# A change to a kernel

A Trainium2 kernel in raw Bass. Each change is traced through the code before it is run; then its result is given, and at the end why.

## The inputs

The reference program's inputs, by name, type and shape:

~~~text
L0_attn_a_x: float32 [1, 2048, 128]
L0_attn_a_Wq: float32 [128, 128]
L0_attn_a_bq: float32 [128]
L0_attn_a_Wk: float32 [128, 128]
L0_attn_a_bk: float32 [128]
L0_attn_a_Wv: float32 [128, 128]
L0_attn_a_bv: float32 [128]
L0_attn_a_Wp: float32 [128, 128]
L0_attn_a_bp: float32 [128]
L0_attn_b_W_qkv: float32 [128, 384]
L0_attn_b_b_qkv: float32 [384]
L0_attn_b_W_out: float32 [128, 128]
L0_attn_b_b_out: float32 [128]
L0_ffn_W_r: float32 [128, 128]
L0_ffn_W_k: float32 [128, 128]
L0_ffn_W_v: float32 [128, 128]
L0_ffn_mu_r: float32 [128]
L0_ffn_mu_k: float32 [128]
~~~

## The kernel

This version passes the check below. Parts that the changes do not touch are left out, as marked.

~~~python
from contextlib import ExitStack
import numpy as np
import concourse.bass as bass
from concourse import mybir
F32 = mybir.dt.float32
BF16 = mybir.dt.bfloat16
ALU = mybir.AluOpType
ACT = mybir.ActivationFunctionType
AX_X = mybir.AxisListType.X
P = 128
S = 2048
H, HD = 16, 8
TILES = S // P
CHUNK = 512
CHUNKS = S // CHUNK
TPC = CHUNK // P
HG = 4
GROUPS = H // HG
UNITS = GROUPS * CHUNKS
STEPS = TILES
ROWS = HG * TPC
KC = S // CHUNK
LEAD = 4
LAG = 2
RING = 4
VW = HD + 1
STRIP = 32
PARTS_Q = (0, 0, 1, 0, 2, 1)
PARTS_K = (0, 1, 0, 2, 0, 1)
MROW = 64
SCALE = float(1.0 / np.sqrt(HD))
EPS = 1e-5
ROPE_BASE = 10000.0
(BQ, BK, BQ_SWAP, BK_SWAP, MU_R, MU_K, BV, BP, B_OUT, B_QKV) = range(10)
N_COLS = 6
N_ROWS = 12
def build(nc, x_in, wq, bq, wk, bk, wv, bv, wp, bp, w_qkv, b_qkv, w_out, b_out,
          w_r, w_k, w_v, mu_r, mu_k, cos_t, sin_t, zero_rows, out):
    with ExitStack() as ctx:
        def sb(name, shape, dt):
            return ctx.enter_context(nc.sbuf_tensor(name, shape, dt))
        def sem(name):
            return ctx.enter_context(nc.semaphore(name))
        psum = ctx.enter_context(nc.psum_tensor("psum", [P, 8, CHUNK], F32))
        x = sb("x", [P, TILES, P], F32)
        xnT = sb("xnT", [P, 1 + S], F32)
        attn = sb("attn", [P, TILES, P], F32)
# ... lines 48 to 51 left out
        probs = sb("probs", [P, RING, HG * CHUNK], F32)
# ... lines 53 to 56 left out
        def in_probs(slot, half):
            return probs[:, slot, half * 2 * CHUNK:(half + 1) * 2 * CHUNK].rearrange("p (b t) -> p b t", b=2)
# ... lines 59 to 67 left out
        relu = in_probs(1, 1)
        act2 = in_probs(2, 0)
        qkv = kst[:].bitcast(F32)[:, 0:TILES * 3 * P].rearrange("p (n e) -> p n e", n=TILES)
        prod = probs[:, 0:3, :]
        hs = qflat.bitcast(F32)[:, 0:TILES * H * H].rearrange("p (n e) -> p n e", n=TILES)
        he = qflat.bitcast(F32)[:, TILES * H * H:2 * TILES * H * H].rearrange("p (n e) -> p n e", n=TILES)
        ctx_raw = probs[:, 3, :].rearrange("p (n e) -> p n e", n=TILES)
        hmax = sb("hmax", [P, TPC * H], F32)
        hden = sb("hden", [P, TPC * H], F32)
        hrden = sb("hrden", [P, TPC * H], F32)
        wa = sb("wa", [P, 4, P], F32)
        wsw = sb("wsw", [P, 2, P], F32)
        wqkv = sb("wqkv", [P, 3 * P], F32)
# ... lines 81 to 87 left out
        ident = sb("ident", [P, P], F32)
# ... lines 89 to 95 left out
        mpart = sb("mpart", [P, ROWS * KC], F32)
# ... lines 97 to 100 left out
        scratch = [nc.dram_tensor("k_scratch", (3, P, S), BF16, kind="Internal").ap(),
                   nc.dram_tensor("q_scratch", (3, P, S), BF16, kind="Internal").ap()]
# ... lines 103 to 114 left out
        dve_step = sem("dve_step")
# ... lines 116 to 131 left out
        sm_ready = sem("sm_ready")
        sm_free = sem("sm_free")
        st_ready = sem("st_ready")
        exp_done = sem("exp_done")
# ... lines 136 to 140 left out
        o_done = sem("o_done")
        max_step = sem("max_step")
        max_turned = sem("max_turned")
        max_copied = sem("max_copied")
        qkv_ready = sem("qkv_ready")
        qkv_copied = sem("qkv_copied")
        hs_ready = sem("hs_ready")
        he_ready = sem("he_ready")
        ctx_ready = sem("ctx_ready")
        xb_ready = sem("xb_ready")
        op_ready = sem("op_ready")
        x_new = sem("x_new")
        mixed = sem("mixed")
# ... lines 154 to 159 left out
        MSTEPS = 6
        def turn_bank(c):
            return psum[:, c % 2, :]
        def proj_bank(n):
            return psum[:, 2 + n % 2, :]
        def swap_bank(n):
            return psum[:, 4 + n % 2, :]
        def out_bank(c):
            return psum[:, 6 + c % 2, :]
        def qkv_bank(n):
            return psum[:, 2 + n % 4, 0:3 * P]
        def st_bank(pair, jj):
            return psum[:, 2 * pair + jj, :]
        def st_pair(pair):
            return psum[:, 2 * pair:2 * pair + 2, :]
        def sm_bank(kc):
            return psum[:, 4 + kc % 2, :]
        acc = psum[:, 6, :]
        misc = psum[:, 7, :]
        misc_b = misc.bitcast(BF16)
        misc_o = misc.rearrange("p (q j e) -> p q j e", q=TPC, j=HG)
        def k_cols(unit, j, first, n):
            return kst[:, bass.ds(((unit // CHUNKS) % 2) * (HG * S) + (j * S + first), n)]
        def q_cols(unit, j, first, n):
            return qflat[:, bass.ds(((unit // CHUNKS) % 2) * (HG * S) + (unit % CHUNKS) * CHUNK + (j * S + first), n)]
        def max_row(unit, t):
            return (unit + 1, t + LEAD) if t < STEPS - LEAD else (unit + 2, t + LEAD - STEPS)
        def attention_units(eng, body):
            body(0, True, True, False)
            with eng.Fori(1, UNITS - 2) as unit:
                body(unit, True, True, True)
            body(UNITS - 2, True, False, True)
            body(UNITS - 1, False, False, True)
        block = ctx.enter_context(nc.Block())
        @block.sync
        def _(sp):
            for c in range(CHUNKS):
                src = x_in[c * CHUNK:(c + 1) * CHUNK, :].rearrange("(n p) d -> p n d", p=P)
                sp.dma_start(x[:, c * TPC:(c + 1) * TPC, :], src).then_inc(x_loaded, 16)
            for i, w in enumerate((wq, wk, wv, wp)):
                sp.dma_start(wa[:, i, :], w).then_inc(w_loaded, 16)
            sp.dma_start(wqkv[:], w_qkv).then_inc(w_loaded, 16)
            sp.dma_start(wout[:], w_out).then_inc(w_loaded, 16)
            for i, w in enumerate((w_r, w_k, w_v)):
                sp.dma_start(wf_in[:, i, :], w).then_inc(w_loaded, 16)
            sp.dma_start(cos, cos_t).then_inc(trig_loaded, 16)
            sp.dma_start(sin, sin_t).then_inc(trig_loaded, 16)
            for n in range(2 * CHUNKS):
                c, kq = n // 2, n % 2
                sp.wait_ge(lo_ready, n + 1)
                cs = slice(c * CHUNK, (c + 1) * CHUNK)
                sp.dma_start(scratch[kq][:, :, cs].rearrange("s p t -> p s t"),
                             parts[kq][:, :, cs]).then_inc(scratch_written, 16)
            sp.wait_ge(scratch_written, 2 * CHUNKS * 16)
            sp.wait_ge(zeroed, 1)
            for g in range(GROUPS):
                half = g % 2
                if g >= 2:
                    sp.wait_ge(exp_done, 2 + 2 * STEPS * CHUNKS * (g - 1))
                heads = slice(g * HG * HD, (g + 1) * HG * HD)
                kdst = kst[:].rearrange("p (a j t) -> p a j t", a=2, j=HG)
                for slot in range(len(PARTS_K)):
                    at = slice(HD * slot, HD * slot + HD)
                    sp.dma_start(kdst[at, half], scratch[0][PARTS_K[slot], heads, :].rearrange(
                        "(j d) t -> d j t", j=HG)).then_inc(stack_loading, 16)
                    sp.dma_start(qst[at, half].rearrange("p j c t -> p j (c t)"),
                                 scratch[1][PARTS_Q[slot], heads, :].rearrange(
                                     "(j d) t -> d j t", j=HG)).then_inc(stack_loading, 16)
                sp.dma_start(qst[MROW:MROW + 3, half].rearrange("p j c t -> p (j c t)").bitcast(F32),
                             zero_rows).then_inc(stack_loading, 16)
                sp.wait_ge(stack_loading, 13 * 16 * (g + 1))
                sp.sem_inc(stacks_ready, 1)
            for c in range(CHUNKS):
                sp.wait_ge(x_new, 3 * CHUNKS + c + 1)
                dst = out[c * CHUNK:(c + 1) * CHUNK, :].rearrange("(n p) d -> p n d", p=P)
                sp.dma_start(dst, x[:, c * TPC:(c + 1) * TPC, :]).then_inc(stored, 16)
            sp.wait_ge(stored, 16 * CHUNKS)
        @block.gpsimd
        def _(pool):
            def row(slot, src):
                pool.dma_start(rows[0:1, slot, :], src).then_inc(rows_loaded, 16)
# ... lines 241 to 272 left out
        def _(act):
# ... lines 274 to 283 left out
            def layer_norm(layer):
                act.wait_ge(var_ready, layer + 1)
                act.activation(std[:], veps[:], ACT.Sqrt).then_inc(std_ready, 1)
                for c in range(CHUNKS):
                    copy_turned(CHUNKS * (layer + (layer + 1) // 2) + c, c)
            def copy_turned(n, c):
                act.wait_ge(turned, n + 1)
                act.copy(xnT[:, 1 + c * CHUNK:1 + (c + 1) * CHUNK], turn_bank(c)).then_inc(turned_copied, 1)
            def split():
                for n in range(2 * CHUNKS + 1):
                    if n < 2 * CHUNKS:
                        c, kq = n // 2, n % 2
                        act.wait_ge(comb_ready, n + 1)
                        act.copy(parts[kq][:, 0, c * CHUNK:(c + 1) * CHUNK], comb[:, n % 2, :]).then_inc(hi_ready, 1)
                    if n >= 1:
                        c, kq = (n - 1) // 2, (n - 1) % 2
# ... lines 300 to 302 left out
            def copy_max(unit, half):
                act.wait_ge(max_turned, unit * 2 + (half + 1))
                act.copy(qst[MROW:MROW + 3, bass.ds((unit // CHUNKS) % 2, 1), 2 * half:2 * half + 2,
                             bass.ds(unit % CHUNKS, 1), :],
                         misc_b[MROW:MROW + 3, :].rearrange("p (a j c t) -> p a j c t", a=1, j=2, c=1)
                         ).then_inc(max_copied, 1)
            def unit_body(unit, has_next, has_second, has_before):
                for t in range(STEPS):
                    for pair in range(2):
                        act.wait_ge(st_ready, unit * 2 * STEPS + (2 * t + pair + 1))
                        if pair == 0:
                            act.wait_ge(pv_done, unit * STEPS + (t + 1))
                        act.activation(probs[:, t % RING, pair * 2 * CHUNK:(pair + 1) * 2 * CHUNK],
                                       st_pair(pair).rearrange("p a t -> p (a t)"),
                                       ACT.Exp, scale=SCALE).then_inc(exp_done, 1)
                    if t == 0 and has_before:
                        act.wait_ge(pv_done, unit * STEPS + RING)
                        act.copy(o_unit[:], acc).then_inc(o_copied, 1)
                    if has_next and t in (STEPS - 3, STEPS - 2):
                        copy_max(unit + 1, t - (STEPS - 3))
            def finish_attention(c0):
                for c in range(CHUNKS):
                    copy_turned(c0 + c, c)
            def ffn(f):
                for c in range(CHUNKS):
                    n = CHUNKS * f + c
                    act.wait_ge(rk_ready, n + 1)
                    if c >= 2:
                        act.wait_ge(x_new, CHUNKS * (2 * f + 1) + c - 1)
                        act.wait_ge(kv_ready, n - 1)
                    act.activation(gate[:, c % 2, :], proj_bank(c), ACT.Sigmoid).then_inc(gate_ready, 1)
                    act.activation(relu[:, c % 2, :], swap_bank(c), ACT.Relu).then_inc(relu_ready, 1)
                    act.wait_ge(relu_ready, n + 1)
                    act.activation(act2[:, c % 2, :], relu[:, c % 2, :], ACT.Square).then_inc(act_ready, 1)
            def head_attention():
                for c in range(CHUNKS + 1):
                    for i in range(TPC if c < CHUNKS else 0):
                        n = TPC * c + i
                        act.wait_ge(qkv_ready, n + 1)
                        act.copy(qkv[:, n, :], qkv_bank(n)).then_inc(qkv_copied, 1)
                for c in range(CHUNKS):
                    act.wait_ge(hs_ready, c + 1)
                    act.activation(he[:, c * TPC:(c + 1) * TPC, :], hs[:, c * TPC:(c + 1) * TPC, :],
                                   ACT.Exp, scale=SCALE).then_inc(he_ready, 1)
# ... lines 347 to 363 left out
        def _(dve):
            steps = [0]
            def step(ins):
                steps[0] += 1
                ins.then_inc(dve_step, 1)
                return steps[0]
# ... lines 370 to 384 left out
            def layer_norm(layer):
                for n in range(TILES):
                    if n % TPC == 0:
                        if layer == 0:
                            dve.wait_ge(x_loaded, 16 * CHUNKS)
                        else:
                            dve.wait_ge(x_new, CHUNKS * (layer - 1) + n // TPC + 1)
                    done = step(dve.bn_stats(stats[:, n, :], x[:, n, :]))
                dve.wait_ge(dve_step, done)
                for n in range(TILES):
                    done = step(dve.bn_aggr(mv[:, n, :], stats[:, n, :]))
                dve.wait_ge(dve_step, done)
                dve.tensor_scalar(veps[:], mv[:, :, 1], EPS, None, ALU.add).then_inc(var_ready, 1)
                dve.wait_ge(std_ready, layer + 1)
                done = step(dve.reciprocal(rstd[:], std[:]))
                dve.wait_ge(dve_step, done)
                for n in range(TILES):
                    last = dve.tensor_scalar(xn[:, n, :], x[:, n, :], mv[:, n, 0:1], rstd[:, n:n + 1],
                                             ALU.subtract, ALU.mult)
                    if n % TPC == TPC - 1:
                        last.then_inc(xn_ready, 1)
            def projections():
# ... lines 407 to 432 left out
                def low(n):
                    c, kq = n // 2, n % 2
                    dve.wait_ge(mid_ready, n + 1)
                    dve.tensor_tensor(parts[kq][:, 2, c * CHUNK:(c + 1) * CHUNK], resid[:, n % 2, :],
                                      parts[kq][:, 1, c * CHUNK:(c + 1) * CHUNK], ALU.subtract).then_inc(lo_ready, 1)
                dve.wait_ge(trig_loaded, 32)
                for n in range(2 * CHUNKS + 2):
# ... lines 440 to 445 left out
                    if n % 2 == 1 and n < 2 * CHUNKS:
# ... lines 447 to 449 left out
                        for i in range(TPC):
                            last = dve.tensor_tensor(
                                v_dst[:, TPC * c + i, :, :, 0:HD],
                                out_bank(c)[:, i * P:(i + 1) * P].rearrange("p (g j d) -> p g j d", g=GROUPS, j=HG),
                                bcast[:, 0, :].rearrange("p (g j d) -> p g j d", g=GROUPS, j=HG), ALU.add)
                        last.then_inc(v_used, 1)
            def take_max(unit, r, kc):
                dve.wait_ge(sm_ready, unit * ROWS * KC + (KC * r + kc + 1))
                if r == 0 and kc == 0 and not (isinstance(unit, int) and unit == 0):
                    dve.wait_ge(max_step, unit * MSTEPS - (MSTEPS - 1))
                dve.tensor_reduce(mpart[:, KC * r + kc:KC * r + kc + 1], sm_bank(kc), AX_X,
                                  ALU.max).then_inc(sm_free, 1)
            def max_parts(unit, i):
                def wait_step(k):
                    dve.wait_ge(max_step, unit * MSTEPS + k)
                if i == 0:
                    dve.wait_ge(sm_free, unit * ROWS * KC + (ROWS * KC + 2))
                    dve.tensor_reduce(nmax[:], mpart[:].rearrange("p (r k) -> p r k", k=KC), AX_X, ALU.max,
                                      negate=True).then_inc(max_step, 1)
                if i == 1:
                    wait_step(1)
                    dve.tensor_copy(nmax_p[:, :, 0], nmax[:]).then_inc(max_step, 1)
                if i == 2:
                    wait_step(2)
                    dve.tensor_tensor(nmax_r[:, 0, :], nmax[:], nmax_p[:, :, 0], ALU.subtract).then_inc(max_step, 1)
                if i == 3:
                    wait_step(3)
                    dve.tensor_copy(nmax_p[:, :, 1], nmax_r[:, 0, :]).then_inc(max_step, 1)
                if i == 4:
                    wait_step(4)
                    dve.tensor_tensor(nmax_r[:, 1, :], nmax_r[:, 0, :], nmax_p[:, :, 1],
                                      ALU.subtract).then_inc(max_step, 1)
                if i == 5:
                    wait_step(5)
                    dve.tensor_copy(nmax_p[:, :, 2], nmax_r[:, 1, :]).then_inc(max_step, 1)
            def norm_recip(unit):
                dve.wait_ge(o_turned, unit + 1)
                dve.reciprocal(rden[:].rearrange("p (q j e) -> p q j e", q=TPC, e=1),
                               misc_o[:, :, :, HD:VW]).then_inc(rden_ready, 1)
            def norm_mul(unit):
                dve.wait_ge(rden_ready, unit + 1)
                dve.tensor_tensor(
                    attn[:, bass.ds((unit % CHUNKS) * TPC, TPC), bass.ds((unit // CHUNKS) * (HG * HD), HG * HD)
                         ].rearrange("p q (j d) -> p q j d", j=HG),
                    misc_o[:, :, :, 0:HD],
                    rden[:].rearrange("p (q j e) -> p q j e", q=TPC, e=1).to_broadcast([P, TPC, HG, HD]),
                    ALU.mult).then_inc(o_done, 1)
            def unit_body(unit, has_next, has_second, has_before):
                for t in range(STEPS):
                    there = has_next if t < STEPS - LEAD else has_second
                    for kc in range(KC):
                        if there:
                            v, r = max_row(unit, t)
                            take_max(v, r, kc)
                        if has_before and t == 2 and kc == 2:
                            norm_recip(unit - 1)
                        if has_before and t == 2 and kc == 3:
                            norm_mul(unit - 1)
                        k = (t - (STEPS - LEAD)) * KC + kc + 1
                        if has_next and 0 <= k < MSTEPS:
                            max_parts(unit + 1, k)
            def attention():
                for r in range(ROWS):
                    for kc in range(KC):
                        take_max(0, r, kc)
                for i in range(MSTEPS):
                    max_parts(0, i)
                for r in range(LEAD):
                    for kc in range(KC):
                        take_max(1, r, kc)
                attention_units(dve, unit_body)
                norm_recip(UNITS - 1)
                norm_mul(UNITS - 1)
            def head_attention():
                head = qkv[:].rearrange("p n (h e) -> p n h e", h=H)
                shape = [P, H, H, HD]
                done = {}
                def products(i, kind, n):
                    buf = i % 3
                    if i >= 3:
                        dve.wait_ge(dve_step, done["sum", i - 3])
                    if kind == "qk":
                        dve.wait_ge(qkv_copied, n + 1)
                        q = head[:, n, :, 0:HD].unsqueeze(2).to_broadcast(shape)
                        k = head[:, n, :, HD:2 * HD].unsqueeze(1).to_broadcast(shape)
                        dst = prod[:, buf, :].rearrange("p (h g d) -> p h g d", h=H, g=H)
                    else:
                        if n % TPC == 0:
                            dve.wait_ge(he_ready, n // TPC + 1)
                        q = he[:, n, :].rearrange("p (h g) -> p h g", h=H).unsqueeze(2).to_broadcast([P, H, HD, H])
                        k = head[:, n, :, 2 * HD:3 * HD].rearrange("p g d -> p d g").unsqueeze(1).to_broadcast(
                            [P, H, HD, H])
                        dst = prod[:, buf, :].rearrange("p (h d g) -> p h d g", h=H, d=HD)
                    done["product", i] = step(dve.tensor_tensor(dst, q, k, ALU.mult))
                def sums(i, kind, n):
                    dve.wait_ge(dve_step, done["product", i])
                    if kind == "qk":
                        done["sum", i] = step(dve.tensor_reduce(
                            hs[:, n, :], prod[:, i % 3, :].rearrange("p (s d) -> p s d", d=HD), AX_X, ALU.add))
                    else:
                        done["sum", i] = step(dve.tensor_reduce(
                            ctx_raw[:, n, :], prod[:, i % 3, :].rearrange("p (s g) -> p s g", g=H), AX_X, ALU.add))
                def after(i, kind, n):
                    if n % TPC != TPC - 1:
                        return
                    c = n // TPC
                    tiles = slice(c * TPC, (c + 1) * TPC)
                    if kind == "qk":
                        dve.wait_ge(dve_step, done["sum", i])
                        sc = hs[:, tiles, :].rearrange("p n (h g) -> p (n h) g", h=H)
                        got = step(dve.tensor_reduce(hmax[:], sc, AX_X, ALU.max))
                        dve.wait_ge(dve_step, got)
                        dve.tensor_tensor(sc, sc, hmax[:].unsqueeze(2).to_broadcast([P, TPC * H, H]),
                                          ALU.subtract).then_inc(hs_ready, 1)
                        dve.wait_ge(hs_ready, c + 1)
                    else:
                        got = step(dve.tensor_reduce(hden[:], he[:, tiles, :].rearrange(
                            "p n (h g) -> p (n h) g", h=H), AX_X, ALU.add))
                        dve.wait_ge(dve_step, got)
                        got = step(dve.reciprocal(hrden[:], hden[:]))
                        dve.wait_ge(dve_step, got)
                        got = step(dve.tensor_tensor(
                            attn[:, tiles, :].rearrange("p n (h d) -> p (n h) d", h=H),
                            ctx_raw[:, tiles, :].rearrange("p n (h d) -> p (n h) d", h=H),
                            hrden[:].unsqueeze(2).to_broadcast([P, TPC * H, HD]), ALU.mult))
                        dve.wait_ge(dve_step, got)
                        dve.sem_inc(ctx_ready, 1)
                items = []
                for c in range(CHUNKS + 1):
                    if c < CHUNKS:
                        items += [("qk", TPC * c + i) for i in range(TPC)]
                    if c >= 1:
                        items += [("pv", TPC * (c - 1) + i) for i in range(TPC)]
                for i in range(len(items) + 1):
                    if i < len(items):
                        products(i, *items[i])
                    if i >= 1:
                        sums(i - 1, *items[i - 1])
                        after(i - 1, *items[i - 1])
            def output_projection(a):
                dve.wait_ge(xb_ready, a + 1)
                for c in range(CHUNKS):
                    dve.wait_ge(op_ready, CHUNKS * a + c + 1)
                    xc = x[:, c * TPC:(c + 1) * TPC, :].rearrange("p n d -> p (n d)")
                    dve.tensor_tensor(xc, out_bank(c), xc, ALU.add).then_inc(x_new, 1)
            def ffn(a):
                layer = 2 * a + 1
                def mixes(c):
                    dve.wait_ge(turned_copied, CHUNKS * (3 * a + 2) + c + 1)
                    if c >= 2:
                        dve.wait_ge(rk_ready, CHUNKS * a + c - 1)
                    cur = xnT[:, 1 + c * CHUNK:1 + (c + 1) * CHUNK]
                    prev = xnT[:, c * CHUNK:(c + 1) * CHUNK]
                    dve.tensor_scalar(ffn_r[:, c % 2, :], cur, cols[:, MU_R:MU_R + 1], None, ALU.mult)
                    done = step(dve.tensor_scalar(ffn_k[:, c % 2, :], cur, cols[:, MU_K:MU_K + 1], None, ALU.mult))
                    dve.wait_ge(dve_step, done)
                    dve.scalar_tensor_tensor(out=ffn_r[:, c % 2, :], in0=prev, scalar=omu[:, 0:1],
                                             in1=ffn_r[:, c % 2, :], op0=ALU.mult, op1=ALU.add)
                    dve.scalar_tensor_tensor(out=ffn_k[:, c % 2, :], in0=prev, scalar=omu[:, 1:2],
                                             in1=ffn_k[:, c % 2, :], op0=ALU.mult, op1=ALU.add).then_inc(mixed, 1)
                def gated(c):
                    dve.wait_ge(kv_ready, CHUNKS * a + c + 1)
                    dve.wait_ge(gate_ready, CHUNKS * a + c + 1)
                    done = step(dve.tensor_tensor(gate[:, c % 2, :], out_bank(c), gate[:, c % 2, :], ALU.mult))
                    dve.wait_ge(dve_step, done)
                    xc = x[:, c * TPC:(c + 1) * TPC, :].rearrange("p n d -> p (n d)")
                    dve.tensor_tensor(xc, gate[:, c % 2, :], xc, ALU.add).then_inc(x_new, 1)
                for c in range(CHUNKS + 1):
                    if c < CHUNKS:
                        mixes(c)
                    if c >= 1:
                        gated(c - 1)
# ... lines 622 to 634 left out
        def _(pe):
# ... lines 636 to 649 left out
            def turn(tile_of, n, c):
                if c >= 2:
                    pe.wait_ge(turned_copied, n - 1)
                for i in range(TPC):
                    last = pe.transpose(turn_bank(c)[:, i * P:(i + 1) * P], tile_of(TPC * c + i), ident[:])
                last.then_inc(turned, 1)
            def layer_norm(layer):
                for c in range(CHUNKS):
                    pe.wait_ge(xn_ready, CHUNKS * layer + c + 1)
                    turn(lambda i: xn[:, i, :], CHUNKS * (layer + (layer + 1) // 2) + c, c)
            def projections():
# ... lines 661 to 664 left out
                for c in range(CHUNKS):
                    pe.wait_ge(turned_copied, c + 1)
                    xc = xnT[:, 1 + c * CHUNK:1 + (c + 1) * CHUNK]
                    for kq in range(2):
# ... lines 669 to 672 left out
                        pe.matmul(swap_bank(n), wsw[:, 1 - kq, :], xc, start=True,
                                  stop=True).then_inc(proj_ready, 1)
                    if c >= 2:
                        pe.wait_ge(v_used, c - 1)
                    for i in range(TPC):
                        last = pe.matmul(out_bank(c)[:, i * P:(i + 1) * P], xc[:, i * P:(i + 1) * P], w_v,
                                         start=True, stop=True)
                    last.then_inc(v_ready, 1)
            def max_scores(unit, r, kc):
                j, qt = r // TPC, r % TPC
                pe.wait_ge(sm_free, unit * ROWS * KC + (KC * r + kc + 1))
                pe.matmul(sm_bank(kc), q_cols(unit, j, qt * P, P), k_cols(unit, j, kc * CHUNK, CHUNK),
                          start=True, stop=True).then_inc(sm_ready, 1)
            def scores(unit, t, pair):
                pe.wait_ge(exp_done, unit * 2 * STEPS + (2 * t + pair + 1))
                for jj in range(2):
                    j = 2 * pair + jj
                    last = pe.matmul(st_bank(pair, jj), k_cols(unit, j, t * P, P), q_cols(unit, j, 0, CHUNK),
                                     start=True, stop=True)
                last.then_inc(st_ready, 1)
            def product_v(unit, t):
                if t == 0:
                    pe.wait_ge(v_unit_ready, unit + 1)
                pe.wait_ge(exp_done, unit * 2 * STEPS + (2 * t + 2 + 2))
                for j in range(HG):
                    last = pe.matmul(acc[STRIP * j:STRIP * (j + 1), :], v_unit[:, t, j, :],
                                     probs[:, t % RING, j * CHUNK:(j + 1) * CHUNK],
                                     start=(t == 0), stop=(t == STEPS - 1))
                last.then_inc(pv_done, 1)
            def turn_output(unit):
                pe.wait_ge(o_copied, unit + 1)
                pe.wait_ge(o_done, unit + 1)
                for q in range(TPC):
                    last = pe.transpose(misc[:, q * P:(q + 1) * P], o_unit[:, q * P:(q + 1) * P], ident[:])
                last.then_inc(o_turned, 1)
            def turn_max(unit, half):
                if half == 0:
                    pe.wait_ge(max_step, unit * MSTEPS + MSTEPS)
                    pe.wait_ge(o_done, 1 if isinstance(unit, int) and unit < 2 else unit)
                else:
                    pe.wait_ge(max_copied, unit * 2 + 1)
                for i in range(ROWS // 2):
                    last = pe.transpose(misc_b[MROW:MROW + 3, i * P:(i + 1) * P],
                                        nmax_p[:, half * (ROWS // 2) + i, :], ident_b[:])
                last.then_inc(max_turned, 1)
            def unit_body(unit, has_next, has_second, has_before):
                pe.wait_ge(max_copied, unit * 2 + 2)
                for t in range(STEPS):
                    there = has_next if t < STEPS - LEAD else has_second
                    v, r = max_row(unit, t)
                    last_step = t == STEPS - 1
                    if t == STEPS - LEAD and has_second:
                        pe.wait_ge(stacks_ready, (unit + 2) // CHUNKS + 1)
                    scores(unit, t, 0)
                    if there:
                        max_scores(v, r, 0)
                    if last_step:
                        product_v(unit, t - LAG)
                    elif there:
                        max_scores(v, r, 1)
                    scores(unit, t, 1)
                    if last_step:
                        if there:
                            max_scores(v, r, 1)
                        product_v(unit, t - 1)
                    if there:
                        max_scores(v, r, 2)
                        max_scores(v, r, 3)
                    if t == 2 and has_before:
                        turn_output(unit - 1)
                    if has_next and t in (STEPS - 3, STEPS - 2):
                        turn_max(unit + 1, t - (STEPS - 3))
                    if last_step:
                        product_v(unit, t)
                    elif t >= LAG:
                        product_v(unit, t - LAG)
            def attention():
                pe.wait_ge(stacks_ready, 1)
                for r in range(ROWS):
                    for kc in range(KC):
                        max_scores(0, r, kc)
                for r in range(LEAD):
                    for kc in range(KC):
                        max_scores(1, r, kc)
                    if r == 1:
                        turn_max(0, 0)
                turn_max(0, 1)
                attention_units(pe, unit_body)
                turn_output(UNITS - 1)
            def head_qkv():
                for n in range(TILES):
                    pe.wait_ge(turned_copied, 3 * CHUNKS + n // TPC + 1)
                    if n >= 4:
                        pe.wait_ge(qkv_copied, n - 3)
                    first = 1 + n * P
                    pe.matmul(qkv_bank(n), xnT[:, first:first + P], wqkv[:], start=True, stop=False)
                    pe.matmul(qkv_bank(n), ones_row[:], rows[0:1, B_QKV:N_ROWS, :].rearrange("p k d -> p (k d)"),
                              start=False, stop=True).then_inc(qkv_ready, 1)
            def output_projection(a):
                if a == 0:
                    pe.wait_ge(o_done, UNITS + 1)
                for c in range(CHUNKS):
                    if a == 1:
                        pe.wait_ge(ctx_ready, c + 1)
                    turn(lambda i: attn[:, i, :], CHUNKS * (3 * a + 1) + c, c)
                for c in range(CHUNKS):
                    pe.wait_ge(turned_copied, CHUNKS * (3 * a + 1) + c + 1)
                    if c >= 2:
                        pe.wait_ge(x_new, CHUNKS * 2 * a + c - 1)
                    for i in range(TPC):
                        first = 1 + (TPC * c + i) * P
                        last = pe.matmul(out_bank(c)[:, i * P:(i + 1) * P], xnT[:, first:first + P],
                                         (wa[:, 3, :], wout[:])[a], start=True, stop=True)
                    last.then_inc(op_ready, 1)
            def ffn(a):
                def gates(c):
                    pe.wait_ge(mixed, CHUNKS * a + c + 1)
                    if c >= 2:
                        pe.wait_ge(relu_ready, CHUNKS * a + c - 1)
                    for i in range(TPC):
                        pe.matmul(proj_bank(c)[:, i * P:(i + 1) * P], ffn_r[:, c % 2, i * P:(i + 1) * P],
                                  wfT[:, 0, :], start=True, stop=True)
                    pe.matmul(swap_bank(c), wfT[:, 1, :], ffn_k[:, c % 2, :], start=True,
                              stop=True).then_inc(rk_ready, 1)
                def values(c):
                    pe.wait_ge(act_ready, CHUNKS * a + c + 1)
                    if c >= 2:
                        pe.wait_ge(x_new, CHUNKS * (2 * a + 1) + c - 1)
                    for i in range(TPC):
                        last = pe.matmul(out_bank(c)[:, i * P:(i + 1) * P], act2[:, c % 2, i * P:(i + 1) * P],
                                         wfT[:, 2, :], start=True, stop=True)
                    last.then_inc(kv_ready, 1)
                for c in range(CHUNKS + 1):
                    if c < CHUNKS:
                        gates(c)
                    if c >= 1:
                        values(c - 1)
# ... lines 810 to 812 left out
            attention()
            output_projection(0)
            layer_norm(1)
            ffn(0)
            layer_norm(2)
            head_qkv()
            output_projection(1)
            layer_norm(3)
            ffn(1)
def rope_tables():
    inv_freq = (np.float32(1.0) / np.float32(ROPE_BASE) ** (np.arange(0, HD, 2, dtype=np.float32) / np.float32(HD)))
    freqs = np.arange(S, dtype=np.float32)[:, None] * inv_freq.astype(np.float32)
    cos = np.repeat(np.cos(freqs), 2, axis=-1).T
    sin = np.repeat(np.sin(freqs), 2, axis=-1).T
    sign = np.where(np.arange(HD) % 2 == 0, np.float32(-1.0), np.float32(1.0))[:, None]
    return (np.ascontiguousarray(np.tile(cos, (H, 1)).astype(np.float32)),
            np.ascontiguousarray(np.tile(sin * sign, (H, 1)).astype(np.float32)))
COS, SIN = rope_tables()
ZERO_ROWS = np.zeros((3, HG * S // 2), np.float32)
_INS = ['L0_attn_a_x', 'L0_attn_a_Wq', 'L0_attn_a_bq', 'L0_attn_a_Wk', 'L0_attn_a_bk', 'L0_attn_a_Wv',
# ... lines 833 to 835 left out
def kernel(**inputs):
# ... lines 837 to 843 left out
    for name, a in named.items():
        arrays[f"in_{name}"] = a
        args.append(nc.dram_tensor(f"in_{name}", a.shape, mybir.dt.from_np(a.dtype), kind="ExternalInput").ap())
    args.append(nc.dram_tensor("out_x", (S, P), F32, kind="ExternalOutput").ap())
# ... lines 848 to 851 left out
~~~

## The check

Each version is built for the chip and then run in the instruction-level simulator with its race detector on. The run must end, and the outputs must be finite and agree with the reference within bounds. A version can fail by a data race, a semaphore race, a deadlock, NaN or inf, wrong values, a read of memory that it has not written, or a refusal by the build. The simulator fills memory that was never written with NaN and refuses most reads of bytes that still belong to an earlier tile.

## Change 1, to the kernel above

~~~diff
--- before.py
+++ after.py
@@ -19,7 +19,8 @@
 UNITS = GROUPS * CHUNKS
 STEPS = TILES
 ROWS = HG * TPC
-KC = S // CHUNK
+KC = 2
+KW = S // KC
 LEAD = 4
 LAG = 2
 RING = 4
@@ -71,7 +72,7 @@
         prod = probs[:, 0:3, :]
         hs = qflat.bitcast(F32)[:, 0:TILES * H * H].rearrange("p (n e) -> p n e", n=TILES)
         he = qflat.bitcast(F32)[:, TILES * H * H:2 * TILES * H * H].rearrange("p (n e) -> p n e", n=TILES)
-        ctx_raw = probs[:, 3, :].rearrange("p (n e) -> p n e", n=TILES)
+        ctx_raw = probs[:, 3, 0:CHUNK].rearrange("p (n e) -> p n e", n=TPC)
         hmax = sb("hmax", [P, TPC * H], F32)
         hden = sb("hden", [P, TPC * H], F32)
         hrden = sb("hrden", [P, TPC * H], F32)
@@ -144,6 +145,8 @@
         max_copied = sem("max_copied")
         qkv_ready = sem("qkv_ready")
         qkv_copied = sem("qkv_copied")
+        prod_ready = sem("prod_ready")
+        prod_summed = sem("prod_summed")
         hs_ready = sem("hs_ready")
         he_ready = sem("he_ready")
         ctx_ready = sem("ctx_ready")
@@ -168,12 +171,20 @@
             return psum[:, 6 + c % 2, :]
         def qkv_bank(n):
             return psum[:, 2 + n % 4, 0:3 * P]
-        def st_bank(pair, jj):
-            return psum[:, 2 * pair + jj, :]
-        def st_pair(pair):
-            return psum[:, 2 * pair:2 * pair + 2, :]
-        def sm_bank(kc):
-            return psum[:, 4 + kc % 2, :]
+        def hs_banks(c):
+            return psum[:, 2 + 2 * (c % 2):4 + 2 * (c % 2), :].rearrange("p b t -> p (b t)")
+        items = []
+        for c in range(CHUNKS + 1):
+            if c < CHUNKS:
+                items += [("qk", TPC * c + i) for i in range(TPC)]
+            if c >= 1:
+                items += [("pv", TPC * (c - 1) + i) for i in range(TPC)]
+        def summed_by_dve(kind, n):
+            return kind == "pv" and n // TPC == CHUNKS - 1
+        def st_bank(j):
+            return psum[:, j % 2, :]
+        def sm_banks(kc):
+            return psum[:, 2 + 2 * kc:4 + 2 * kc, :].rearrange("p b t -> p (b t)")
         acc = psum[:, 6, :]
         misc = psum[:, 7, :]
         misc_b = misc.bitcast(BF16)
@@ -215,7 +226,7 @@
             for g in range(GROUPS):
                 half = g % 2
                 if g >= 2:
-                    sp.wait_ge(exp_done, 2 + 2 * STEPS * CHUNKS * (g - 1))
+                    sp.wait_ge(exp_done, 2 + HG * STEPS * CHUNKS * (g - 1))
                 heads = slice(g * HG * HD, (g + 1) * HG * HD)
                 kdst = kst[:].rearrange("p (a j t) -> p a j t", a=2, j=HG)
                 for slot in range(len(PARTS_K)):
@@ -308,12 +319,11 @@
                          ).then_inc(max_copied, 1)
             def unit_body(unit, has_next, has_second, has_before):
                 for t in range(STEPS):
-                    for pair in range(2):
-                        act.wait_ge(st_ready, unit * 2 * STEPS + (2 * t + pair + 1))
-                        if pair == 0:
+                    for j in range(HG):
+                        act.wait_ge(st_ready, unit * HG * STEPS + (HG * t + j + 1))
+                        if j == 0:
                             act.wait_ge(pv_done, unit * STEPS + (t + 1))
-                        act.activation(probs[:, t % RING, pair * 2 * CHUNK:(pair + 1) * 2 * CHUNK],
-                                       st_pair(pair).rearrange("p a t -> p (a t)"),
+                        act.activation(probs[:, t % RING, j * CHUNK:(j + 1) * CHUNK], st_bank(j),
                                        ACT.Exp, scale=SCALE).then_inc(exp_done, 1)
                     if t == 0 and has_before:
                         act.wait_ge(pv_done, unit * STEPS + RING)
@@ -457,7 +467,7 @@
                 dve.wait_ge(sm_ready, unit * ROWS * KC + (KC * r + kc + 1))
                 if r == 0 and kc == 0 and not (isinstance(unit, int) and unit == 0):
                     dve.wait_ge(max_step, unit * MSTEPS - (MSTEPS - 1))
-                dve.tensor_reduce(mpart[:, KC * r + kc:KC * r + kc + 1], sm_bank(kc), AX_X,
+                dve.tensor_reduce(mpart[:, KC * r + kc:KC * r + kc + 1], sm_banks(kc), AX_X,
                                   ALU.max).then_inc(sm_free, 1)
             def max_parts(unit, i):
                 def wait_step(k):
@@ -501,13 +511,14 @@
                         if there:
                             v, r = max_row(unit, t)
                             take_max(v, r, kc)
-                        if has_before and t == 2 and kc == 2:
+                        if has_before and t == 2 and kc == 0:
                             norm_recip(unit - 1)
-                        if has_before and t == 2 and kc == 3:
+                        if has_before and t == 2 and kc == 1:
                             norm_mul(unit - 1)
                         k = (t - (STEPS - LEAD)) * KC + kc + 1
-                        if has_next and 0 <= k < MSTEPS:
-                            max_parts(unit + 1, k)
+                        if has_next and 0 <= k < MSTEPS // 2:
+                            max_parts(unit + 1, 2 * k)
+                            max_parts(unit + 1, 2 * k + 1)
             def attention():
                 for r in range(ROWS):
                     for kc in range(KC):
@@ -521,71 +532,69 @@
                 norm_recip(UNITS - 1)
                 norm_mul(UNITS - 1)
             def head_attention():
-                head = qkv[:].rearrange("p n (h e) -> p n h e", h=H)
-                shape = [P, H, H, HD]
+                head = qkv.rearrange("p n (h e) -> p n h e", h=H)
                 done = {}
                 def products(i, kind, n):
                     buf = i % 3
                     if i >= 3:
-                        dve.wait_ge(dve_step, done["sum", i - 3])
+                        dve.wait_ge(prod_summed, i - 2)
                     if kind == "qk":
                         dve.wait_ge(qkv_copied, n + 1)
-                        q = head[:, n, :, 0:HD].unsqueeze(2).to_broadcast(shape)
-                        k = head[:, n, :, HD:2 * HD].unsqueeze(1).to_broadcast(shape)
-                        dst = prod[:, buf, :].rearrange("p (h g d) -> p h g d", h=H, g=H)
+                        shape = [P, HD, H, H]
+                        in0 = head[:, n, :, 0:HD].rearrange("p h d -> p d h").unsqueeze(3).to_broadcast(shape)
+                        in1 = head[:, n, :, HD:2 * HD].rearrange("p g d -> p d g").unsqueeze(2).to_broadcast(shape)
+                        dst = prod[:, buf, :].rearrange("p (d h g) -> p d h g", h=H, g=H)
                     else:
                         if n % TPC == 0:
                             dve.wait_ge(he_ready, n // TPC + 1)
-                        q = he[:, n, :].rearrange("p (h g) -> p h g", h=H).unsqueeze(2).to_broadcast([P, H, HD, H])
-                        k = head[:, n, :, 2 * HD:3 * HD].rearrange("p g d -> p d g").unsqueeze(1).to_broadcast(
-                            [P, H, HD, H])
-                        dst = prod[:, buf, :].rearrange("p (h d g) -> p h d g", h=H, d=HD)
-                    done["product", i] = step(dve.tensor_tensor(dst, q, k, ALU.mult))
+                        shape = [P, H, H, HD]
+                        in0 = he[:, n, :].rearrange("p (h g) -> p g h", h=H).unsqueeze(3).to_broadcast(shape)
+                        in1 = head[:, n, :, 2 * HD:3 * HD].unsqueeze(2).to_broadcast(shape)
+                        dst = prod[:, buf, :].rearrange("p (g h d) -> p g h d", g=H, h=H)
+                    dve.tensor_tensor(dst, in0, in1, ALU.mult).then_inc(prod_ready, 1)
                 def sums(i, kind, n):
-                    dve.wait_ge(dve_step, done["product", i])
-                    if kind == "qk":
-                        done["sum", i] = step(dve.tensor_reduce(
-                            hs[:, n, :], prod[:, i % 3, :].rearrange("p (s d) -> p s d", d=HD), AX_X, ALU.add))
-                    else:
-                        done["sum", i] = step(dve.tensor_reduce(
-                            ctx_raw[:, n, :], prod[:, i % 3, :].rearrange("p (s g) -> p s g", g=H), AX_X, ALU.add))
-                def after(i, kind, n):
-                    if n % TPC != TPC - 1:
-                        return
-                    c = n // TPC
-                    tiles = slice(c * TPC, (c + 1) * TPC)
-                    if kind == "qk":
-                        dve.wait_ge(dve_step, done["sum", i])
-                        sc = hs[:, tiles, :].rearrange("p n (h g) -> p (n h) g", h=H)
-                        got = step(dve.tensor_reduce(hmax[:], sc, AX_X, ALU.max))
-                        dve.wait_ge(dve_step, got)
-                        dve.tensor_tensor(sc, sc, hmax[:].unsqueeze(2).to_broadcast([P, TPC * H, H]),
-                                          ALU.subtract).then_inc(hs_ready, 1)
-                        dve.wait_ge(hs_ready, c + 1)
-                    else:
-                        got = step(dve.tensor_reduce(hden[:], he[:, tiles, :].rearrange(
-                            "p n (h g) -> p (n h) g", h=H), AX_X, ALU.add))
-                        dve.wait_ge(dve_step, got)
-                        got = step(dve.reciprocal(hrden[:], hden[:]))
-                        dve.wait_ge(dve_step, got)
-                        got = step(dve.tensor_tensor(
-                            attn[:, tiles, :].rearrange("p n (h d) -> p (n h) d", h=H),
-                            ctx_raw[:, tiles, :].rearrange("p n (h d) -> p (n h) d", h=H),
-                            hrden[:].unsqueeze(2).to_broadcast([P, TPC * H, HD]), ALU.mult))
-                        dve.wait_ge(dve_step, got)
-                        dve.sem_inc(ctx_ready, 1)
-                items = []
-                for c in range(CHUNKS + 1):
-                    if c < CHUNKS:
-                        items += [("qk", TPC * c + i) for i in range(TPC)]
+                    dve.wait_ge(prod_ready, i + 1)
+                    dve.tensor_reduce(ctx_raw[:, n % TPC, :], prod[:, i % 3, :].rearrange("p (g s) -> p s g", g=H),
+                                      AX_X, ALU.add).then_inc(prod_summed, 1)
+                def shift(i, c):
+                    dve.wait_ge(prod_summed, i + 1)
+                    sc = hs_banks(c).rearrange("p (s g) -> p s g", g=H)
+                    got = step(dve.tensor_reduce(hmax[:], sc, AX_X, ALU.max))
+                    dve.wait_ge(dve_step, got)
+                    dve.tensor_tensor(hs[:, c * TPC:(c + 1) * TPC, :].rearrange("p n (h g) -> p (n h) g", h=H), sc,
+                                      hmax[:].unsqueeze(2).to_broadcast([P, TPC * H, H]),
+                                      ALU.subtract).then_inc(hs_ready, 1)
+                def denominators(c):
+                    dve.wait_ge(he_ready, c + 1)
                     if c >= 1:
-                        items += [("pv", TPC * (c - 1) + i) for i in range(TPC)]
-                for i in range(len(items) + 1):
+                        dve.wait_ge(ctx_ready, c)
+                    got = step(dve.tensor_reduce(hden[:], he[:, c * TPC:(c + 1) * TPC, :].rearrange(
+                        "p n (h g) -> p (n h) g", h=H), AX_X, ALU.add))
+                    dve.wait_ge(dve_step, got)
+                    done[c] = step(dve.reciprocal(hrden[:], hden[:]))
+                def divide(i, c):
+                    dve.wait_ge(prod_summed, i + 1)
+                    dve.wait_ge(dve_step, done[c])
+                    raw = ctx_raw.rearrange("p n d -> p (n d)") if summed_by_dve("pv", TPC * c) else out_bank(c)
+                    dve.tensor_tensor(attn[:, c * TPC:(c + 1) * TPC, :].rearrange("p n (h d) -> p (n h) d", h=H),
+                                      raw.rearrange("p (s d) -> p s d", d=HD),
+                                      hrden[:].unsqueeze(2).to_broadcast([P, TPC * H, HD]),
+                                      ALU.mult).then_inc(ctx_ready, 1)
+                for i in range(len(items) + 2):
                     if i < len(items):
                         products(i, *items[i])
-                    if i >= 1:
+                        if i >= 1 and summed_by_dve(*items[i - 1]):
+                            sums(i - 1, *items[i - 1])
+                    if i == len(items):
                         sums(i - 1, *items[i - 1])
-                        after(i - 1, *items[i - 1])
+                    kind, n = items[i - 2] if i >= 2 else (None, 0)
+                    if n % TPC == TPC - 1:
+                        if kind == "qk":
+                            shift(i - 2, n // TPC)
+                        else:
+                            divide(i - 2, n // TPC)
+                    if i < len(items) and items[i][0] == "pv" and items[i][1] % TPC == TPC - 1:
+                        denominators(items[i][1] // TPC)
             def output_projection(a):
                 dve.wait_ge(xb_ready, a + 1)
                 for c in range(CHUNKS):
@@ -681,19 +690,18 @@
             def max_scores(unit, r, kc):
                 j, qt = r // TPC, r % TPC
                 pe.wait_ge(sm_free, unit * ROWS * KC + (KC * r + kc + 1))
-                pe.matmul(sm_bank(kc), q_cols(unit, j, qt * P, P), k_cols(unit, j, kc * CHUNK, CHUNK),
-                          start=True, stop=True).then_inc(sm_ready, 1)
-            def scores(unit, t, pair):
-                pe.wait_ge(exp_done, unit * 2 * STEPS + (2 * t + pair + 1))
-                for jj in range(2):
-                    j = 2 * pair + jj
-                    last = pe.matmul(st_bank(pair, jj), k_cols(unit, j, t * P, P), q_cols(unit, j, 0, CHUNK),
-                                     start=True, stop=True)
-                last.then_inc(st_ready, 1)
+                for i in range(KW // CHUNK):
+                    last = pe.matmul(sm_banks(kc)[:, i * CHUNK:(i + 1) * CHUNK], q_cols(unit, j, qt * P, P),
+                                     k_cols(unit, j, kc * KW + i * CHUNK, CHUNK), start=True, stop=True)
+                last.then_inc(sm_ready, 1)
+            def scores(unit, t, j):
+                pe.wait_ge(exp_done, unit * HG * STEPS + (HG * t + j + 1))
+                pe.matmul(st_bank(j), k_cols(unit, j, t * P, P), q_cols(unit, j, 0, CHUNK),
+                          start=True, stop=True).then_inc(st_ready, 1)
             def product_v(unit, t):
                 if t == 0:
                     pe.wait_ge(v_unit_ready, unit + 1)
-                pe.wait_ge(exp_done, unit * 2 * STEPS + (2 * t + 2 + 2))
+                pe.wait_ge(exp_done, unit * HG * STEPS + (HG * (t + 1) + 2))
                 for j in range(HG):
                     last = pe.matmul(acc[STRIP * j:STRIP * (j + 1), :], v_unit[:, t, j, :],
                                      probs[:, t % RING, j * CHUNK:(j + 1) * CHUNK],
@@ -720,32 +728,24 @@
                 for t in range(STEPS):
                     there = has_next if t < STEPS - LEAD else has_second
                     v, r = max_row(unit, t)
-                    last_step = t == STEPS - 1
                     if t == STEPS - LEAD and has_second:
                         pe.wait_ge(stacks_ready, (unit + 2) // CHUNKS + 1)
-                    scores(unit, t, 0)
                     if there:
                         max_scores(v, r, 0)
-                    if last_step:
-                        product_v(unit, t - LAG)
-                    elif there:
+                    scores(unit, t, 0)
+                    scores(unit, t, 1)
+                    if there:
                         max_scores(v, r, 1)
-                    scores(unit, t, 1)
-                    if last_step:
-                        if there:
-                            max_scores(v, r, 1)
-                        product_v(unit, t - 1)
-                    if there:
-                        max_scores(v, r, 2)
-                        max_scores(v, r, 3)
-                    if t == 2 and has_before:
+                    if t == LAG and has_before:
                         turn_output(unit - 1)
                     if has_next and t in (STEPS - 3, STEPS - 2):
                         turn_max(unit + 1, t - (STEPS - 3))
-                    if last_step:
-                        product_v(unit, t)
-                    elif t >= LAG:
+                    if t >= LAG:
                         product_v(unit, t - LAG)
+                    scores(unit, t, 2)
+                    scores(unit, t, 3)
+                for t in range(STEPS - LAG, STEPS):
+                    product_v(unit, t)
             def attention():
                 pe.wait_ge(stacks_ready, 1)
                 for r in range(ROWS):
@@ -768,6 +768,25 @@
                     pe.matmul(qkv_bank(n), xnT[:, first:first + P], wqkv[:], start=True, stop=False)
                     pe.matmul(qkv_bank(n), ones_row[:], rows[0:1, B_QKV:N_ROWS, :].rearrange("p k d -> p (k d)"),
                               start=False, stop=True).then_inc(qkv_ready, 1)
+            def head_sums():
+                for i, (kind, n) in enumerate(items):
+                    if summed_by_dve(kind, n):
+                        continue
+                    c = n // TPC
+                    if kind == "qk":
+                        if n % TPC == 0 and c >= 2:
+                            pe.wait_ge(hs_ready, c - 1)
+                        dst, terms = hs_banks(c)[:, (n % TPC) * H * H:(n % TPC + 1) * H * H], HD
+                    else:
+                        if n % TPC == 0 and c >= 2:
+                            pe.wait_ge(ctx_ready, c - 1)
+                        dst, terms = out_bank(c)[:, (n % TPC) * P:(n % TPC + 1) * P], H
+                    pe.wait_ge(prod_ready, i + 1)
+                    w = H * H * HD // terms
+                    for k in range(terms):
+                        last = pe.matmul(dst, ident[:], prod[:, i % 3, k * w:(k + 1) * w],
+                                         start=(k == 0), stop=(k == terms - 1))
+                    last.then_inc(prod_summed, 1)
             def output_projection(a):
                 if a == 0:
                     pe.wait_ge(o_done, UNITS + 1)
@@ -816,6 +835,8 @@
             ffn(0)
             layer_norm(2)
             head_qkv()
+            pe.wait_ge(qkv_copied, TILES)
+            head_sums()
             output_projection(1)
             layer_norm(3)
             ffn(1)
~~~

### Trace

1. The diff, hunk by hunk:
   - Constants: `KC` goes from 4 to 2, and `KW` = 1024 is new.
   - `ctx_raw` shrinks to `probs[:, 3, 0:CHUNK]`, four tiles.
   - New semaphores `prod_ready` and `prod_summed`.
   - PSUM: `hs_banks` (2-3 or 4-5), `items` and `summed_by_dve` move up, `st_bank(j)` uses 0-1, and `sm_banks(kc)` uses 2-3 or 4-5.
   - sync: the `exp_done` threshold uses `HG`.
   - scalar: one Exp per head.
   - vector attention: `take_max` reads 1024 columns, `norm_*` runs at kc 0 and 1, and `max_parts` runs two per slot.
   - vector head attention: product layouts, `sums`, `shift`, `denominators`, `divide` and loop.
   - tensor: `max_scores`, `scores`, `product_v`, the `unit_body` order, `head_sums`, and its call after `qkv_copied`.

2. Score banks. Score s = 4t+j writes bank s%2 and waits for `exp_done` at 64·unit+s+1. The sync threshold `2 + ...` and the two-slot rule give a starting count of 2 (the setup lines are left out). The wait then means exp s-2 is done, which is the last reader of that bank. `product_v` at t=0 waits for 6, which is 2 plus four exps. The sync wait at g=2 is 2+4·16·4 = 258, all of units 0-3. These agree.

3. Max banks. Row r, kc has index 2r+kc, and the wait on `sm_free` at index+1, with a start of 2, means index-2 is reduced. That index used the same bank pair. Each matmul writes 512 fp32, one bank. The prologue now touches banks 2-3 too; `stacks_ready` follows `scratch_written` and all eight `lo_ready`, so the projection data has been consumed.

4. `max_parts` placement. k = (t-12)·2+kc+1. At t=11, kc=1, k=0 runs parts 0 and 1 after row 15. At t=12, k=1 runs parts 2,3 and k=2 runs parts 4,5. Part 0 waits for `sm_free` at 32·unit+34, all 32 reductions plus 2. The next unit's row 0 waits for part 0's increment. `turn_max` at t=13 finds all six steps issued.

5. Could tensor and scalar block each other?
   - Step t=2: `turn_output(unit - 1)` needs `o_copied`, which scalar issues after the t=0 exps and `pv_done` at 16·unit+4. Both tail products of the previous unit were issued before this unit.
   - Step t=4: the exp needs `pv_done` at 16·unit+5, and product 0 was issued at t=2.
   - Step t=14: `turn_max` half 1 waits for the half 0 copy, which follows the t=13 exps. Scores (13,2) and (13,3) are already issued.
   - Last step: products 14 and 15 follow score (15,3). No cycle appears.

6. Is `acc` overwritten before scalar copies it? `product_v(unit, 0)` waits only for t=0 exps, but `turn_output(unit - 1)` stands before it in the t=2 trip and waits for `o_copied`. The misc bank is likewise guarded by `o_done` and `max_copied`.

7. Head sums, shapes. A qk product is (d h g), so eight slices of 256 accumulate through `ident` into [128,256]. Four tiles fill two banks. A pv product is (g h d), so sixteen slices of 128 give (h d). Each group stops before the next opens in its bank, so the bank-wide clearing of written bits, which the Trainium skill's PSUM page attributes to a group's first matmul, harms nothing. `divide` has a single PSUM input.

8. Reuse in head attention. `hs_banks(2)` waits for `hs_ready` 1, and `out_bank(2)` waits for `ctx_ready` 1. The qkv banks are released by `qkv_copied` at 16. `hmax` is rewritten by `shift(1)` at i=9, after `products(8)` waited for `he_ready` 1, which follows the first subtract. `denominators(3)` at i=31 waits for `ctx_ready` 3, issued at i=29. Counts agree.

9. Who increments `prod_summed`? Items are 0-3 qk; 4-7 qk, 8-11 pv; 12-15 qk, 16-19 pv; 20-23 qk, 24-27 pv; 28-31 pv. Tensor sums items 0-27. Vector sums 28-31, through `dve.tensor_reduce(...).then_inc(prod_summed, 1)`. So one semaphore counts two engines. Through i=28 only tensor increments. In the middle, at i=13, `divide(11, 0)` waits for 12, which can only be items 0-11.

10. Is item 27 ordered before vector's first increment? At i=28, `products(28)` waits for 26. At i=29, `products(29)` waits for 27, which proves items 0-26. Next, still at i=29, `sums(28)` waits only for `prod_ready` 29, a vector count, and increments `prod_summed`. No wait for 28 stands before it. `denominators(2)` at i=27 waits on `he_ready` and `ctx_ready`, neither of which comes from item 27's sum. So tensor's increment for item 27 and vector's for item 28 are unordered.

11. What waits for 28? The same trip, i=29, calls `divide(27, 2)`, with `dve.wait_ge(prod_summed, 28)`. Items 0-26 plus vector's item 28 also make 28. The wait can pass with item 27's sixteen matmuls unfinished, and `divide` then reads `out_bank(2)` columns 384-511 in bank 6 while tensor may write that bank. The PSUM page calls two engines in one bank and quadrant a collision. Next, `products(30)` waits for 28 as well and rewrites buffer 0, which item 27 reads. `products(31)` at 29 rewrites buffer 1, whose item 28 was summed by vector.

12. Does another line repair it? Tensor's item 27 waits for `prod_ready` 28 and has its own queue; nothing on vector between i=27 and `divide(27, 2)` depends on its completion. In practice tensor may finish during products 28 and 29, so values could be right, yet the order is only timing. At the end, `divide(31, 3)` waits for 32, the full total, which is safe.

13. Weighing. The attention rewrite closes by its counts, and no deadlock or illegal operand is visible. The fault met first is the wait for 28 on `prod_summed`, which increments from tensor (item 27) or vector (item 28) can meet. The data hazards on bank 6 and product buffer 0 follow from that wait. A race detector should name the semaphore first; a report as a data race is the nearer alternative.

Verdict before the run: it fails with a semaphore race (chance of passing: 8 in 100).

### Result

The version failed with a semaphore race.

~~~text
SemaphoreRace: DVE (I-2123) waits for semaphore $145 prod_summed >= 28, which can be met by DVE (I-2121) (incremented it to 28) and also by PE (I-5072) (incremented it to 29): on hardware the wait may pass after either.
~~~

## Trying a fix

Steps 10 and 11 found it: the message's wait for `prod_summed >= 28` is met by DVE's sum of item 28 (to 28), while PE's increment for item 27 came later (to 29). DVE must see all 28 PE sums before adding to the count, so `sums` needs the wait.

~~~diff
--- before.py
+++ after.py
@@ -555,4 +555,5 @@
                 def sums(i, kind, n):
                     dve.wait_ge(prod_ready, i + 1)
+                    dve.wait_ge(prod_summed, i)
                     dve.tensor_reduce(ctx_raw[:, n % TPC, :], prod[:, i % 3, :].rearrange("p (g s) -> p s g", g=H),
                                       AX_X, ALU.add).then_inc(prod_summed, 1)
~~~

`sums(28)` now waits for 28, which only tensor's items 0 to 27 can supply, so every vector increment follows them. `divide(27, 2)` and `products(30)` then prove item 27. Item 27 needs only `prod_ready` 28 and earlier waits, all supplied before trip 29, so no deadlock should arise. Later sums wait for the vector engine's own previous increment. A hidden fault in the output projection or the last layers remains the main risk, and it looks small. Chance of passing: 90 in 100.

The patched version passed the check.

The run confirms the new wait in `sums` and shows no second fault; the patched version was not run on a chip. It cures the order while keeping the split of sums and the shared count. It gives up overlap between vector's reduction of item 28 and tensor's matmuls for item 27. For items 29 to 31 the line adds waits on vector's own previous sum, more than the handover needs. No other printed place needs mending.

## Why change 1 failed

The deciding rule comes from the message: a wait must not be one that either of two increments can meet when nothing orders them. An increment that the wait did not count is safe when it is ordered after the wait, or after the increments that were counted.

Before the change vector made both the products and their sums, and the `done["sum", i]` waits named counts of `dve_step`, which vector's own `step` calls raised.

The result on a chip could be wrong (not run): `divide` could read bank 6 during item 27's matmuls. The Trainium skill's PSUM page says such a same-bank, same-quadrant access raises an error and mostly gives wrong data to the reader. `products(30)` could also overwrite buffer 0 while tensor reads it.

The trace in hindsight. The forecast before the first run was right, and steps 10 and 11 decided it. Two steps are false in a detail. Step 1 says that `items` and `summed_by_dve` move up; only `items` moves, and `summed_by_dve` is new. Step 6 says "`product_v(unit, 0)` waits only for t=0 exps"; at t=0 it also has `pe.wait_ge(v_unit_ready, unit + 1)`. The conclusion of step 6 stands, since `turn_output` comes first. Steps 2 to 5 rest in part on starting counts in left-out setup lines. The result settles step 12's doubt about timing: vector did increment first in the simulator. In the patched version the hazards on bank 6 and buffer 0 are removed by the wait for all 28 tensor sums, which stands before vector's first increment.

To carry over. When work counted by one semaphore is divided between two engines, list the producer of each count. For each wait, check that every increment it does not count is ordered after the wait or after the increments it counts. At a handover like this one, waiting for the first engine's last increment before the second engine's first increment is one way to get that order.
